# Routed expert feed-forward blocks around causal self-attention for four batches

A Trainium2 kernel in raw Bass, and a series of changes to it. Each change is traced through the code, then its result is given.

schedule() builds one list, ORDER, of timed items, and every engine block walks that list and runs the branches for its own kinds. A feed-forward chunk n goes through the gu banks on tensor, a tanh into hid on scalar, two products on vector, a weighting on gpsimd, and a split into ht_hi and ht_lo, which the "d" matmuls read. Transposes, routing and attention share the three PSUM banks of ra; USE numbers the items, ra_full counts fills and ra_free counts releases per bank. Several buffers, among them parts, stage, ct_hi and ct_lo, lie over the bytes of probs. Semaphore counts written into each branch are the only order between engines.

## The inputs

The reference program's inputs, by name, type and shape:

~~~text
L0_attn_x: float32 [4, 512, 256]
L0_attn_Wq: float32 [256, 256]
L0_attn_bq: float32 [256]
L0_attn_Wk: float32 [256, 256]
L0_attn_bk: float32 [256]
L0_attn_Wv: float32 [256, 256]
L0_attn_bv: float32 [256]
L0_attn_Wo: float32 [256, 256]
L0_attn_bo: float32 [256]
L0_ffn_Wg: float32 [8, 256, 256]
L0_ffn_Wu: float32 [8, 256, 256]
L0_ffn_Wd: float32 [8, 256, 256]
L0_ffn_Wr: float32 [256, 8]
L0_ffn_temperature: float32 [1]
~~~

## The kernel

This version passes the check below. Parts that the changes do not touch are left out, as marked.

~~~python
import concourse.bass as bass
from concourse import mybir
from contextlib import ExitStack
F32 = mybir.dt.float32
F32R = mybir.dt.float32r
BF16 = mybir.dt.bfloat16
I32 = mybir.dt.int32
ALU = mybir.AluOpType
ACT = mybir.ActivationFunctionType
AX = mybir.AxisListType
P = 128
BATCH, T, D = 4, 512, 256
E, F = 8, 256
H = 16
HD = D // H
KT = D // P
FT = F // P
NT = BATCH * T // P
QT = T // P
EPS = 1e-5
GOLD = 0.36787944117144233
LOWER = 0.21231792754821915
UPPER = 0.5
MASKED = -1.0e30
RSQRT_SEED = float(0x5F3759DF)
CB = E * FT
NBLOCK = 2 * BATCH
NCH = NBLOCK * CB
LAG = 2
NG, NA = 3, 3
NHID, NHT = 3, 2
NWB, NWD, NSTAGE, NST = 3, 3, 3, 3
GH = 4
GR = H // GH
HT = T // 2
HM = P // HD
Q_PARTS = (0, 0, 0, 1, 1, 2)
K_PARTS = (0, 1, 2, 0, 1, 0)
KROWS = len(Q_PARTS) * HD
SROWS = KROWS + 2
LAYOUT = [[(0, 0, 0)], [(1, 0, 0)], [(0, 1, 0), (0, 3, 384)], [(1, 1, 0), (1, 3, 384)],
          [(0, 2, 0), (1, 2, 256)]]
WHERE = {(h, j): (k, c) for k, row in enumerate(LAYOUT) for h, j, c in row}
PB = len(LAYOUT)
GB = 2 * PB
MASKS = 3
CONSTS = 9
AHEAD = 7
ROUTE_PIECES = 5
RSTD_PIECES = 4
def f32(ap):
    return ap.bitcast(F32)
class Chain:
    def __init__(self, eng, sem):
        self.eng, self.sem, self.count = eng, sem, 0
    def __call__(self, ins):
        self.count += 1
        ins.then_inc(self.sem, 1)
        self.eng.wait_ge(self.sem, self.count)
def attention_items(b):
# ... lines 61 to 83 left out
    s += [(("gap",), 3.0), (("pv", b, GR - 1), 4.0), (("t1", b, GR - 1), 3.0)]
    s += [(("t2", b, 0), 1.5), (("t2", b, 1), 1.5), (("wo", b, 0), 2.5), (("wo", b, 1), 2.5)]
    return s
def prep_items(q):
    s = [(("rstd", q, k), 0.25 * k) for k in range(RSTD_PIECES)]
    s += [(("ln", q, 0), 1.1), (("ln", q, 1), 1.3), (("xt", q, 0), 1.7), (("xt", q, 1), 2.1), (("z", q), 2.7)]
    s += [(("route", q, k), 3.2 + 0.5 * k) for k in range(ROUTE_PIECES)]
    return s + [(("wt", q), 5.9)]
def schedule():
    at = []
    def put(t, *items):
        at.extend((t, it) for it in items)
    for n in range(NCH):
        put(n, ("g", n, 0))
        put(n + 0.17, ("g", n, 1), ("t", n))
        put(n + 0.34, ("u", n, 0))
        put(n + 0.50, ("u", n, 1), ("h", n))
        for i in range(QT):
            put(n + LAG + 0.66 + 0.08 * i, ("d", n, i))
        put(n + 1.19, ("hi", n))
        put(n + 1.7, ("lo", n))
    for q in range(NBLOCK):
        put(CB * (q + 1) + LAG - 1 + 0.94, ("add", q))
    for e in range(E):
        put(2 * e - 7.5 if e else -20, ("ld", e))
        put(2 * e - 3.0 if e else -8.6, ("sg", e))
        put(2 * e - 2.02 if e else -8.0, ("sd", e))
        put(2 * e - 1.9, ("wds", e))
    for k in range(2):
        put(2 * (E + k) - 7.5, ("la", k))
        put(2 * (E + k) - 3.0, ("sa", k))
    put(-21, ("ldx", 0))
    put(-6.0, ("ldx", 1))
    put(-1.0, ("ldx", 2))
    put(3.0, ("ldx", 3))
    for k in range(RSTD_PIECES):
        put(-9.5, ("rstd", 0, k))
    put(-9.4, ("ln", 0, 0), ("ln", 0, 1))
    put(-9.3, ("xt", 0, 0), ("xt", 0, 1))
    put(-8.3, ("z", 0))
    for k in range(ROUTE_PIECES):
        put(-7.9 + 0.1 * k, ("route", 0, k))
    put(1.15, ("wt", 0))
    wt_at = {0: 1.15}
    for q in range(1, NBLOCK):
        start = CB * (q - 1) + {6: 7.5, 7: 7.8}.get(q, 4.0)
        for it, dt in prep_items(q):
            put(start + dt, it)
        wt_at[q] = start + 5.9
    for n in range(NBLOCK * E):
        put(max(2 * n - 4.0, wt_at[n // E] + 0.05), ("wb", n))
        if n >= E:
            put(2 * n - 2.04, ("wdl", n))
    first, span = 17.95, 21.4
    for b in range(BATCH):
        items = attention_items(b)
        total = sum(w for _, w in items)
        done = 0.0
        for it, w in items:
            put(first + span * (b + done / total) + 0.005, it)
            done += w
    order = [it for _, it in sorted(at, key=lambda x: x[0]) if it[0] != "gap"]
    assert len(set(order)) == len(order)
    return order
RING = ("xt", "z", "wt", "x", "qk", "v", "max", "mt", "exp", "pv", "t1", "t2", "wo")
def build(nc, A, out):
    with ExitStack() as ctx:
        def sb(name, shape, dt=F32):
            return ctx.enter_context(nc.sbuf_tensor(name, shape, dt))
        def sem(name):
            return ctx.enter_context(nc.semaphore(name))
        def bank(name):
            return ctx.enter_context(nc.psum_tensor(name, [P, 512], F32))
        def dram(name, shape, dt):
            return nc.dram_tensor(name, shape, dt, kind="Internal").ap()
        ORDER = schedule()
        USE = {it: k for k, it in enumerate(it for it in ORDER if it[0] in RING)}
# ... lines 161 to 224 left out
        cn = sb("cn", [P, QT, D])
        def over(name, shape, dt, at):
            return nc.alloc_sbuf_tensor_at(name, shape, dt, offset=at)
        x2_hi = over("x2_hi", [P, KT, HT], F32R, cn_at)
        x2_lo = over("x2_lo", [P, KT, HT], F32R, cn_at + 2048)
        stage = [over(f"stage{i}", [P, KT, 3 * D], F32, probs_at + 6144 * i) for i in range(NSTAGE)]
        stage_r = over("stage_r", [P, KT, E], F32, probs_at + 6144 * NSTAGE)
        parts = [over(f"parts{i}", [P, 3, HT], BF16, probs_at + 1536 * i) for i in range(2)]
        ct_hi = [over(f"ct_hi{i}", [P, KT, HT], F32R, probs_at + 6144 + 4096 * i) for i in range(2)]
        ct_lo = [over(f"ct_lo{i}", [P, KT, HT], F32R, probs_at + 8192 + 4096 * i) for i in range(2)]
        rest = over("rest", [P, HT], F32, probs_at + 3072)
        gu = [bank(f"gu{i}") for i in range(NG)]
        dn = [bank(f"dn{i}") for i in range(2)]
        ra = [bank(f"ra{i}") for i in range(NA)]
        wts_dram = dram("wts_rows", (NBLOCK, E, QT, P), F32)
        wd_dram = dram("wd_parts", (E, P, FT * 2 * D), F32)
# ... lines 241 to 283 left out
        out_sem = sem("out_sem")
        def full(it):
            return USE[it] + 1
        def rbank(it):
            return ra[USE[it] % NA]
        def emptied(it):
            return ra_free[USE[it] % NA], USE[it] // NA + 1
        def loads_of(n, ring, first):
            return sum(1 for k in range(first, n + 1) if k % ring == n % ring)
        with nc.Block() as block:
            @block.tensor
            def _(pe):
                mm = nc.tensor.matmul
                def transpose(o, in_):
                    return nc.tensor.transpose(o, in_, ident[:, :])
                pe.wait_ge(consts, CONSTS)
                for it in ORDER:
                    kind = it[0]
                    if kind in RING:
                        o = rbank(it)
                        if USE[it] >= NA:
                            pe.wait_ge(ra_free[USE[it] % NA], USE[it] // NA)
                    if kind in ("g", "u"):
                        n, c = it[1:]
# ... lines 308 to 324 left out
                    if kind == "d":
                        n, i = it[1:]
                        q, k, m, f = n // CB, n % CB, n // FT, n % FT
                        if i == 0:
                            pe.wait_ge(lo_done, n + 1)
                            if f == 0 and q == 0:
                                pe.wait_ge(split_lo, 2 * m + 3)
# ... lines 332 to 343 left out
                    if kind in ("xt", "x"):
# ... lines 345 to 349 left out
                        for i in range(2):
                            for c in range(KT):
                                last = transpose(o[:, (2 * c + i) * P:(2 * c + i + 1) * P],
                                                 xn[m][:, i, c * P:(c + 1) * P])
                        last.then_inc(ra_full, 1)
                    if kind == "z":
                        q = it[1]
# ... lines 357 to 359 left out
                        for i in range(QT):
                            b_, tok = o[:, i * 2 * E:(i + 1) * 2 * E], slice(i * P, (i + 1) * P)
                            for c in range(KT):
                                mm(b_, xt_hi[q % 2][:, c, tok], wr[:, c, :], start=c == 0, stop=False)
                                last = mm(b_, xt_lo[q % 2][:, c, tok], wr[:, c, :], start=False, stop=c == KT - 1)
                        last.then_inc(ra_full, 1)
                    if kind == "wt":
                        pe.wait_ge(wts_done, it[1] + 1)
                        transpose(o[0:QT * E, 0:P], wts[:, :, :].rearrange("p e i -> p (e i)")).then_inc(ra_full, 1)
                    if kind == "qk":
                        b, f, u = it[1:]
# ... lines 371 to 374 left out
                        for c in range(KT):
                            w_hi, w_lo = (wa[:, w, c, s * D + m * P:s * D + (m + 1) * P] for s in range(2))
                            mm(o[:, 0:HT], w_hi, x2_hi[:, c, :], start=c == 0, stop=False)
                            mm(o[:, 0:HT], w_hi, x2_lo[:, c, :], start=False, stop=False)
                            last = mm(o[:, 0:HT], w_lo, x2_hi[:, c, :], start=False, stop=c == KT - 1)
                        last.then_inc(ra_full, 1)
                    if kind in ("v", "wo"):
                        w = 2 if kind == "v" else 3
                        hi, lo = (x2_hi, x2_lo) if kind == "v" else (ct_hi[it[2]], ct_lo[it[2]])
                        if kind == "wo":
                            pe.wait_ge(*emptied(("t2",) + it[1:]))
                        pe.wait_ge(rows_done, 2)
                        for i in range(2):
                            b_, tok = o[:, i * D:(i + 1) * D], slice(i * P, (i + 1) * P)
                            mm(b_, ones[:, :], rows[:, w - 2, :], start=True, stop=False)
                            for c in range(KT):
# ... lines 391 to 393 left out
                                last = mm(b_, lo[:, c, tok], w_hi, start=False, stop=c == KT - 1)
                        last.then_inc(ra_full, 1)
                    if kind == "max":
                        b, g, s = it[1:]
# ... lines 398 to 400 left out
                        mm(o[:, 0:(i + 1) * P], q_st[0:KROWS, G % NST, hh, i * P:(i + 1) * P],
                           k_st[0:KROWS, G % NST, hh, 0:(i + 1) * P], start=True, stop=True).then_inc(ra_full, 1)
                    if kind == "mt":
                        G = it[1] * GR + it[2]
                        pe.wait_ge(*emptied(("max", it[1], it[2], GH * QT - 1)))
                        transpose(o[0:GH * QT, 0:P], mx[G % 2][:, :]).then_inc(ra_full, 1)
                    if kind == "exp":
                        b, g, r = it[1:]
# ... lines 409 to 411 left out
                        for hp, j, c in LAYOUT[r % PB]:
                            hh = 2 * pr + hp
                            last = mm(o[:, c:c + T - j * P], k_st[0:SROWS, G % NST, hh, j * P:(j + 1) * P],
                                      q_st[0:SROWS, G % NST, hh, j * P:T], start=True, stop=True)
                        last.then_inc(ra_full, 1)
                    if kind == "pv":
                        b, g = it[1:]
                        G = b * GR + g
# ... lines 420 to 422 left out
                        for j in range(QT):
                            for hh in range(GH):
                                k, c = WHERE[(hh % 2, j)]
                                last = mm(o[32 * hh:32 * hh + 32, j * P:T], vf[:, j, g * GH + hh, :],
                                          probs[:, hh // 2, k, c:c + T - j * P], start=j == 0, stop=j == QT - 1)
                        last.then_inc(ra_full, 1)
                    if kind == "t1":
                        pe.wait_ge(*emptied(("pv",) + it[1:]))
                        for i in range(QT):
                            last = transpose(o[:, i * P:(i + 1) * P], cx[:, i * P:(i + 1) * P])
                        last.then_inc(ra_full, 1)
                    if kind == "t2":
                        b, p = it[1:]
                        pe.wait_ge(*emptied(("t1", b, GR - 1)))
                        for i in range(2):
                            for c in range(KT):
                                last = transpose(o[:, (2 * c + i) * P:(2 * c + i + 1) * P],
                                                 cn[:, 2 * p + i, c * P:(c + 1) * P])
                        last.then_inc(ra_full, 1)
            @block.scalar
            def _(act):
# ... lines 444 to 453 left out
                def normalise(dst, t):
                    return nc.scalar.activation(dst, x_res[:, t, :], ACT.Identity, scale=rstd[:, t:t + 1],
                                                bias=shift[:, t:t + 1])
                for it in ORDER:
# ... lines 458 to 460 left out
                    if kind in ("xt", "wt", "x", "qk", "v", "mt", "exp", "pv", "t2"):
                        act.wait_ge(ra_full, full(it))
                    if kind == "sg":
                        e = it[1]
# ... lines 465 to 482 left out
                    if kind in ("ln", "aln"):
# ... lines 484 to 488 left out
                        if it in XN_BEFORE:
                            act.wait_ge(ra_full, full(XN_BEFORE[it]))
                        for i in range(2):
                            ins = normalise(xn[m][:, i, :], b * QT + 2 * m + i)
                            ins.then_inc(ln_done if kind == "ln" else aln_done, 1)
                    if kind == "xt":
                        q, m = it[1:]
                        nc.scalar.activation(xt_hi[q % 2][:, :, m * HT:(m + 1) * HT],
                                             o[:, :].rearrange("p (c t) -> p c t", c=KT),
                                             ACT.Copy).then_inc(xhi_done, 1)
                    if kind == "route" and it[2] == 0:
                        act.wait_ge(*emptied(("z", it[1])))
                        act.wait_ge(rows_done, 2)
                        nc.scalar.activation(th[:, :, :], z[:, :, :], ACT.Tanh, scale=half_rt[:, 0:1]).then_inc(th_done, 1)
                    if kind == "route" and it[2] == 1:
                        act.wait_ge(nd_done, it[1] + 1)
                        nc.scalar.activation(texp[:, 0, :, :], ndist[:, :, :], ACT.Tanh, scale=5.0)
                        nc.scalar.activation(texp[:, 1, :, :], ndist[:, :, :], ACT.Tanh,
                                             scale=1.0 / 0.6).then_inc(te_done, 1)
                    if kind == "wt":
                        q = it[1]
                        if q > 0:
                            act.wait_ge(w_st, 16 * q)
                        nc.scalar.activation(wt[:, :], o[0:QT * E, 0:P], ACT.Copy).then_inc(freed, 1)
                    if kind == "t":
                        n = it[1]
                        act.wait_ge(gu_full, 2 * n + 1)
                        if n >= NHID:
                            act.wait_ge(lo_done, n - NHID + 1)
                        nc.scalar.activation(hid[n % NHID][:, :], gu[2 * n % NG][:, :], ACT.Tanh,
                                             scale=0.5).then_inc(tanh_done, 1)
                    if kind == "hi":
                        n = it[1]
                        act.wait_ge(hw_done, n + 1)
                        if n >= NHT:
                            act.wait_ge(down_done, n - NHT + 1)
                        nc.scalar.activation(ht_hi[n % NHT][:, :], hid[n % NHID][:, :], ACT.Copy).then_inc(hi_done, 1)
                    if kind == "x":
                        b, f = it[1:]
                        if f == 1:
                            act.wait_ge(ra_full, full(("v", b, 0)))
                        if f == 0 and b > 0:
                            act.wait_ge(ra_full, full(("t2", b - 1, 1)))
                        nc.scalar.activation(x2_hi[:, :, :], o[:, :].rearrange("p (c t) -> p c t", c=KT),
                                             ACT.Copy).then_inc(x2hi_done, 1)
                    if kind == "qk":
                        b, f, u = it[1:]
                        k, bias = b * 8 + f * 4 + u, (bq, bk)[u % 2]
                        if k >= 2:
                            act.wait_ge(qk_st[k % 2], 16 * (k // 2))
                        if b > 0 and f == 0 and u < 2:
                            act.wait_ge(ra_full, full(("pv", b - 1, GR - 1)))
                        nc.scalar.activation(parts[k % 2][:, 0, :], o[:, 0:HT], ACT.Identity,
                                             bias=bias[:, u // 2:u // 2 + 1]).then_inc(qk_h, 1)
# ... lines 543 to 547 left out
                    if kind == "v":
                        b, f = it[1:]
                        act.wait_ge(consts, CONSTS)
                        if b > 0:
                            act.wait_ge(ra_full, full(("pv", b - 1, GR - 1)))
                        ins = nc.scalar.activation(vf[:, 2 * f:2 * f + 2, :, 0:HD],
                                                   o[:, :].rearrange("p (i h c) -> p i h c", i=2, c=HD), ACT.Copy)
                        ins.then_inc(freed, 1)
                    if kind == "mt":
                        G = it[1] * GR + it[2]
# ... lines 558 to 561 left out
                        if G >= NST:
                            act.wait_ge(ra_full, full(("exp", (G - NST) // GR, (G - NST) % GR, GB - 1)))
                        for c in range(2):
                            act.dma_start(q_st[KROWS + c:KROWS + c + 1, G % NST, :, :].rearrange("a h t -> a (h t)"),
                                          mp[:, c, :]).then_inc(mx_ld[G % NST], 16)
                    if kind == "exp":
                        b, g, r = it[1:]
                        if r == 0 and g == 0:
                            for i in range(2):
                                act.wait_ge(qk_st[i], 16 * (4 * b + 4))
                        if r == 0 and b + g > 0:
                            prev = ("pv", b, g - 1) if g else ("pv", b - 1, GR - 1)
                            act.wait_ge(ra_full, full(prev))
                        nc.scalar.activation(probs[:, r // PB, r % PB, :], o[:, :], ACT.Exp,
                                             scale=HD ** -0.5).then_inc(freed, 1)
                    if kind == "pv":
                        b, g = it[1:]
                        if b + g > 0:
                            act.wait_ge(ra_full, full(("t1", b, g - 1) if g else ("t1", b - 1, GR - 1)))
                        nc.scalar.activation(cx[:, :], o[:, :], ACT.Copy).then_inc(freed, 1)
                    if kind == "t2":
                        b, p = it[1:]
                        nc.scalar.activation(ct_hi[p][:, :, :], o[:, :].rearrange("p (c t) -> p c t", c=KT),
                                             ACT.Copy).then_inc(chi_done, 1)
            @block.vector
            def _(dve):
                link = Chain(dve, own)
                a3 = (slice(None),) * 3
                def wide(ap):
                    return ap.unsqueeze(2).to_broadcast([P, QT, E])
# ... lines 592 to 614 left out
                def best(vals):
                    link(nc.vector.tensor_reduce(out=top[:, :], in_=vals, axis=AX.X, op=ALU.max))
                    link(nc.vector.tensor_tensor(eq[a3], vals, wide(top[:, :]), ALU.is_equal))
                    link(nc.vector.tensor_tensor(eq[a3], eq[a3], rev[a3], ALU.mult))
                    link(nc.vector.tensor_reduce(out=top[:, :], in_=eq[a3], axis=AX.X, op=ALU.max))
                def route_piece(q, k):
                    if k == 0:
                        dve.wait_ge(th_done, q + 1)
                        link(nc.vector.tensor_scalar(inh[a3], th[a3], 0.5, 0.5, ALU.mult, ALU.add))
                        link(nc.vector.tensor_scalar(zone[a3], inh[a3], UPPER, None, ALU.is_le))
                        link(nc.vector.scalar_tensor_tensor(out=zone[a3], in0=inh[a3], scalar=LOWER, in1=zone[a3],
                                                            op0=ALU.is_ge, op1=ALU.mult))
                        link(nc.vector.tensor_scalar(inh[a3], inh[a3], GOLD, None, ALU.subtract))
                        nc.vector.scalar_tensor_tensor(out=ndist[a3], in0=inh[a3], scalar=-1.0, in1=inh[a3],
                                                       op0=ALU.mult, op1=ALU.min).then_inc(nd_done, 1)
                        dve.wait_ge(nd_done, q + 1)
                    if k == 1:
                        best(ndist[a3])
                        link(nc.vector.tensor_tensor(pick[a3], rev[a3], wide(top[:, :]), ALU.is_equal))
                        link(nc.vector.scalar_tensor_tensor(out=second[a3], in0=pick[a3], scalar=MASKED, in1=ndist[a3],
                                                            op0=ALU.mult, op1=ALU.add))
                    if k == 2:
                        best(second[a3])
                        link(nc.vector.tensor_tensor(eq[a3], rev[a3], wide(top[:, :]), ALU.is_equal))
                        link(nc.vector.tensor_tensor(pick[a3], pick[a3], eq[a3], ALU.add))
                    if k == 3:
                        dve.wait_ge(te_done, q + 1)
                        nc.vector.tensor_scalar(rnum[:, :, :, :], texp[:, :, :, :], 1.0, None, ALU.add)
                        link(nc.vector.tensor_scalar(rden[:, :, :, :], texp[:, :, :, :], -1.0, 1.0, ALU.mult, ALU.add))
                        link(nc.vector.reciprocal(rden[:, :, :, :], rden[:, :, :, :]))
                        link(nc.vector.tensor_tensor(rnum[:, :, :, :], rnum[:, :, :, :], rden[:, :, :, :], ALU.mult))
                        nc.vector.tensor_tensor(zone[a3], rnum[:, 0, :, :], zone[a3], ALU.mult)
                        link(nc.vector.tensor_tensor(pick[a3], rnum[:, 1, :, :], pick[a3], ALU.mult))
                        nc.vector.tensor_reduce(out=sums[:, 0, :], in_=zone[a3], axis=AX.X, op=ALU.add)
                        link(nc.vector.tensor_reduce(out=sums[:, 1, :], in_=pick[a3], axis=AX.X, op=ALU.add))
                    if k == 4:
                        link(nc.vector.tensor_scalar(sums[:, 1, :], sums[:, 1, :], 1e-8, None, ALU.max))
                        link(nc.vector.reciprocal(sums[:, 1, :], sums[:, 1, :]))
                        link(nc.vector.scalar_tensor_tensor(out=sums[:, 2, :], in0=sums[:, 0, :], scalar=1e-8,
                                                            in1=sums[:, 1, :], op0=ALU.is_lt, op1=ALU.mult))
                        link(nc.vector.tensor_tensor(pick[a3], pick[a3], wide(sums[:, 2, :]), ALU.mult))
                        link(nc.vector.tensor_tensor(zone[a3], zone[a3], pick[a3], ALU.add))
                        link(nc.vector.tensor_reduce(out=sums[:, 3, :], in_=zone[a3], axis=AX.X, op=ALU.add))
                        link(nc.vector.tensor_scalar(sums[:, 3, :], sums[:, 3, :], 1e-8, None, ALU.max))
                        link(nc.vector.reciprocal(sums[:, 3, :], sums[:, 3, :]))
                        if q > 0:
                            dve.wait_ge(ra_full, full(("wt", q - 1)))
                        nc.vector.scalar_tensor_tensor(out=wts[:, :, :].rearrange("p e i -> p i e"), in0=zone[a3],
                                                       scalar=0.25, in1=wide(sums[:, 3, :]), op0=ALU.mult,
                                                       op1=ALU.mult).then_inc(wts_done, 1)
                dve.wait_ge(split_hi, 1)
                nc.vector.tensor_tensor(wr[:, :, E:2 * E], stage_r[:, :, :], f32(wr[:, :, 0:E]),
                                        ALU.subtract).then_inc(split_lo, 1)
                dve.wait_ge(split_hi, 2)
                dve.wait_ge(consts, CONSTS)
# ... lines 670 to 673 left out
                for it in ORDER:
# ... lines 675 to 677 left out
                    if kind == "sg":
                        e = it[1]
                        dve.wait_ge(split_hi, 2 * e + 3)
                        nc.vector.tensor_tensor(wgu_lo[:, e, :, :], stage[e % NSTAGE][:, :, 0:2 * F],
                                                f32(wgu_hi[:, e, :, :]), ALU.subtract).then_inc(split_lo, 1)
                    if kind == "sd":
                        e = it[1]
                        dve.wait_ge(split_hi, 2 * e + 4)
                        nc.vector.tensor_tensor(wd[e % NWD][:, :, D:2 * D], stage[e % NSTAGE][:, :, 2 * F:2 * F + D],
                                                f32(wd[e % NWD][:, :, 0:D]), ALU.subtract).then_inc(split_lo, 1)
                    if kind == "sa":
                        k = it[1]
# ... lines 690 to 695 left out
                    if kind in ("rstd", "arstd"):
# ... lines 697 to 700 left out
                        if k == 0 and kind == "rstd" and q >= BATCH:
                            dve.wait_ge(*emptied(("wo", b, 0)))
                            dve.wait_ge(*emptied(("wo", b, 1)))
                        if k == 0 and kind == "arstd":
                            dve.wait_ge(x_done, 2 * b + 2)
                        ins = rstd_piece(b, k)
                        if ins is not None:
                            ins.then_inc(st_done if kind == "rstd" else ast_done, 1)
                    if kind == "xt":
                        q, m = it[1:]
                        half = slice(m * HT, (m + 1) * HT)
                        dve.wait_ge(xhi_done, 2 * q + m + 1)
                        nc.vector.tensor_tensor(xt_lo[q % 2][:, :, half], o[:, :].rearrange("p (c t) -> p c t", c=KT),
                                                f32(xt_hi[q % 2][:, :, half]), ALU.subtract).then_inc(freed, 1)
                    if kind == "z":
                        dve.wait_ge(ra_full, full(it))
                        nc.vector.tensor_reduce(out=z[a3], in_=o[:, 0:QT * 2 * E].rearrange("p (i s e) -> p i e s", i=QT, s=2),
                                                axis=AX.X, op=ALU.add).then_inc(freed, 1)
                    if kind == "route":
                        route_piece(*it[1:])
                    if kind == "t":
                        n = it[1]
                        tb = hid[n % NHID][:, :]
                        dve.wait_ge(tanh_done, n + 1)
                        nc.vector.scalar_tensor_tensor(out=tb, in0=tb, scalar=1.0, in1=gu[2 * n % NG][:, :], op0=ALU.add,
                                                       op1=ALU.mult).then_inc(gu_free, 1)
                    if kind == "h":
                        n = it[1]
                        tb = hid[n % NHID][:, :]
                        dve.wait_ge(gu_full, 2 * n + 2)
                        dve.wait_ge(gu_free, 2 * n + 1)
                        nc.vector.tensor_tensor(tb, tb, gu[(2 * n + 1) % NG][:, :], ALU.mult).then_inc(gu_free, 1)
                    if kind == "lo":
                        n = it[1]
                        dve.wait_ge(hi_done, n + 1)
                        nc.vector.tensor_tensor(ht_lo[n % NHT][:, :], hid[n % NHID][:, :], f32(ht_hi[n % NHT][:, :]),
                                                ALU.subtract).then_inc(lo_done, 1)
                    if kind == "add":
                        q = it[1]
                        b = q % BATCH
                        dve.wait_ge(down_done, CB * (q + 1))
                        for m in range(2):
                            xt = x_res[:, b * QT + 2 * m:b * QT + 2 * m + 2, :].rearrange("p i d -> p (i d)")
                            nc.vector.tensor_tensor(xt, dn[m][:, :], xt, ALU.add).then_inc(x_done, 1)
                    if kind == "x":
                        b, f = it[1:]
                        dve.wait_ge(x2hi_done, 2 * b + f + 1)
                        nc.vector.tensor_tensor(x2_lo[:, :, :], o[:, :].rearrange("p (c t) -> p c t", c=KT),
                                                f32(x2_hi[:, :, :]), ALU.subtract).then_inc(freed, 1)
                    if kind == "qk":
                        b, f, u = it[1:]
# ... lines 752 to 755 left out
                        nc.vector.scalar_tensor_tensor(out=rest[:, :], in0=o[:, 0:HT], scalar=bias[:, u // 2:u // 2 + 1],
                                                       in1=parts[k % 2][:, 0, :], op0=ALU.add,
                                                       op1=ALU.subtract).then_inc(freed, 1)
                    if kind == "ql":
                        b, f, u = it[1:]
                        k = b * 8 + f * 4 + u
                        dve.wait_ge(qk_m, k + 1)
                        nc.vector.tensor_tensor(parts[k % 2][:, 2, :], rest[:, :], parts[k % 2][:, 1, :],
                                                ALU.subtract).then_inc(qk_l, 1)
                    if kind == "max":
                        b, g, s = it[1:]
                        w = (s % QT + 1) * P
                        dve.wait_ge(ra_full, full(it))
                        nc.vector.tensor_tensor_reduce(out=junk[:, USE[it] % NA, 0:w], in0=o[:, 0:w], in1=mask[:, T - w:T], scale=1.0,
                                                       scalar=-3.0e38, op0=ALU.add, op1=ALU.max,
                                                       accum_out=mx[(b * GR + g) % 2][:, s:s + 1]).then_inc(freed, 1)
                    if kind == "mt":
                        dve.wait_ge(mh_done, it[1] * GR + it[2] + 1)
                        nc.vector.tensor_tensor(mp[:, 1, :], o[0:GH * QT, 0:P], mp[:, 0, :], ALU.subtract).then_inc(freed, 1)
                    if kind == "t1":
                        b, g = it[1:]
                        heads = o[:, :].rearrange("p (n c) -> p n c", c=2 * HD)
                        dve.wait_ge(ra_full, full(it))
                        link(nc.vector.reciprocal(rec[:, :], heads[:, :, HD]))
                        nc.vector.tensor_tensor(
                            cn[:, :, g * GH * HD:(g + 1) * GH * HD].rearrange("p i (h f) -> p i h f", f=HD),
                            o[:, :].rearrange("p (i h c) -> p i h c", i=QT, c=2 * HD)[:, :, :, 0:HD],
                            rec[:, :].rearrange("p (i h) -> p i h", i=QT).unsqueeze(3).to_broadcast([P, QT, GH, HD]),
                            ALU.mult).then_inc(freed, 1)
                    if kind == "t2":
                        dve.wait_ge(chi_done, 2 * it[1] + it[2] + 1)
                        nc.vector.tensor_tensor(ct_lo[it[2]][:, :, :], o[:, :].rearrange("p (c t) -> p c t", c=KT),
                                                f32(ct_hi[it[2]][:, :, :]), ALU.subtract).then_inc(freed, 1)
                    if kind == "wo":
                        b, p = it[1:]
                        xt = x_res[:, b * QT + 2 * p:b * QT + 2 * p + 2, :].rearrange("p i d -> p (i d)")
                        dve.wait_ge(ra_full, full(it))
                        nc.vector.tensor_tensor(xt, o[:, :], xt, ALU.add).then_inc(freed, 1)
            @block.gpsimd
            def _(pool):
                chain = Chain(pool, consts)
                chain(nc.gpsimd.memset(ident[:, :], 0.0))
                chain(nc.gpsimd.affine_select(out=ident[:, :], in_=ident[:, :], compare_op=ALU.not_equal, fill=1.0, base=0,
                                              pattern=[[-1, P]], channel_multiplier=1))
                chain(nc.gpsimd.memset(ones_f[:, :], 1.0))
                chain(nc.gpsimd.iota(sel[:, :], pattern=[[0, 1]], base=0, channel_multiplier=-1,
                                     allow_small_or_imprecise_dtypes=True))
                chain(nc.gpsimd.iota(rev[:, :, :], pattern=[[0, QT], [-1, E]], base=E, channel_multiplier=0,
                                     allow_small_or_imprecise_dtypes=True))
                chain(nc.gpsimd.memset(mask[:, :], 0.0))
                chain(nc.gpsimd.affine_select(out=mask[:, T - P:T], in_=mask[:, T - P:T], compare_op=ALU.is_ge, fill=MASKED,
                                              base=0, pattern=[[-1, P]], channel_multiplier=1))
                chain(nc.gpsimd.memset(vf[:, :, :, HD:2 * HD], 1.0))
                chain(nc.gpsimd.memset(k_st[KROWS:SROWS, :, :, :], -1.0))
                assert chain.count == CONSTS
                def keep_causal(view, n):
                    nc.gpsimd.affine_select(out=view, in_=view, compare_op=ALU.is_ge, fill=0.0, base=0,
                                            pattern=[[0, n], [1, P]], channel_multiplier=-1).then_inc(mk_done, 1)
                for it in ORDER:
                    kind = it[0]
                    if kind == "hi":
                        n = it[1]
                        m = n // FT
                        tb = hid[n % NHID][:, :]
                        pool.wait_ge(gu_free, 2 * n + 2)
                        pool.wait_ge(wb_ld[m % NWB], 16 * (m // NWB + 1))
                        nc.gpsimd.tensor_tensor(tb, tb, wb[m % NWB][:, :], ALU.mult).then_inc(hw_done, 1)
                    if kind == "exp" and it[3] % PB == PB - 1:
                        pr = it[3] // PB
                        pool.wait_ge(*emptied(it))
                        keep_causal(probs[:, pr, :, 0:P], 5)
                        keep_causal(probs[:, pr, 2:4, 3 * P:4 * P], 2)
                        keep_causal(probs[:, pr, 4:5, 2 * P:3 * P], 1)
            @block.sync
            def _(sp):
                for it in ORDER:
# ... lines 832 to 877 left out
                    if kind == "ql":
# ... lines 879 to 881 left out
                        sp.dma_start(qk_dram[b, u, :, :, f * HT:(f + 1) * HT].rearrange("c p t -> p c t"),
                                     parts[k % 2][:, :, :]).then_inc(qk_st[k % 2], 16)
                    if kind == "st":
                        b, g = it[1:]
                        G, m = b * GR + g, g // 2
                        for i in range(2):
                            sp.wait_ge(qk_st[i], 16 * (4 * b + 3 + m))
                        if G >= NST:
                            sp.wait_ge(ra_full, full(("exp", (G - NST) // GR, (G - NST) % GR, GB - 1)))
                        for w, (stack, parts_of) in enumerate(((q_st, Q_PARTS), (k_st, K_PARTS))):
                            for j, part in enumerate(parts_of):
# ... lines 893 to 903 left out
def kernel(**inputs):
# ... lines 905 to 907 left out
    def raw(name):
        return np.asarray(inputs["L0_" + name])
    def row(name):
        return np.ascontiguousarray(np.broadcast_to(raw(name)[None, :], (P, raw(name).shape[0])))
# ... lines 912 to 927 left out
    A = {n: nc.dram_tensor("in_" + n, a.shape, mybir.dt.from_np(a.dtype), kind="ExternalInput").ap()
         for n, a in arrays.items()}
    out = nc.dram_tensor("out_x", (BATCH * T, D), F32, kind="ExternalOutput").ap()
# ... lines 931 to 934 left out
~~~

## The check

Each version is built for the chip and then run in the instruction-level simulator with its race detector on. The run must end, and the outputs must be finite and agree with the reference within bounds. A version can fail by a data race (a PSUM bank conflict among them), a semaphore race, a deadlock, NaN or inf, wrong values, a read of memory that it has not written, or a refusal by the build. The simulator fills memory that was never written with NaN and refuses most reads of bytes that still belong to an earlier tile.

## Change 1, to the kernel above

This one passes the check and is taken as given; a later change starts from it.

~~~diff
--- before.py
+++ after.py
@@ -101,7 +101,7 @@
         for i in range(QT):
             put(n + LAG + 0.66 + 0.08 * i, ("d", n, i))
         put(n + 1.19, ("hi", n))
-        put(n + 1.7, ("lo", n))
+        put(n + 1.2, ("lo", n))
     for q in range(NBLOCK):
         put(CB * (q + 1) + LAG - 1 + 0.94, ("add", q))
     for e in range(E):
@@ -230,8 +230,8 @@
         stage = [over(f"stage{i}", [P, KT, 3 * D], F32, probs_at + 6144 * i) for i in range(NSTAGE)]
         stage_r = over("stage_r", [P, KT, E], F32, probs_at + 6144 * NSTAGE)
         parts = [over(f"parts{i}", [P, 3, HT], BF16, probs_at + 1536 * i) for i in range(2)]
-        ct_hi = [over(f"ct_hi{i}", [P, KT, HT], F32R, probs_at + 6144 + 4096 * i) for i in range(2)]
-        ct_lo = [over(f"ct_lo{i}", [P, KT, HT], F32R, probs_at + 8192 + 4096 * i) for i in range(2)]
+        ct_hi = over("ct_hi", [P, KT, HT], F32R, probs_at + 6144)
+        ct_lo = over("ct_lo", [P, KT, HT], F32R, probs_at + 8192)
         rest = over("rest", [P, HT], F32, probs_at + 3072)
         gu = [bank(f"gu{i}") for i in range(NG)]
         dn = [bank(f"dn{i}") for i in range(2)]
@@ -380,7 +380,7 @@
                         last.then_inc(ra_full, 1)
                     if kind in ("v", "wo"):
                         w = 2 if kind == "v" else 3
-                        hi, lo = (x2_hi, x2_lo) if kind == "v" else (ct_hi[it[2]], ct_lo[it[2]])
+                        hi, lo = (x2_hi, x2_lo) if kind == "v" else (ct_hi, ct_lo)
                         if kind == "wo":
                             pe.wait_ge(*emptied(("t2",) + it[1:]))
                         pe.wait_ge(rows_done, 2)
@@ -581,7 +581,11 @@
                         nc.scalar.activation(cx[:, :], o[:, :], ACT.Copy).then_inc(freed, 1)
                     if kind == "t2":
                         b, p = it[1:]
-                        nc.scalar.activation(ct_hi[p][:, :, :], o[:, :].rearrange("p (c t) -> p c t", c=KT),
+                        if p == 1:
+                            act.wait_ge(ra_full, full(("wo", b, 0)))
+                        if p == 0 and b > 0:
+                            act.wait_ge(ra_full, full(("wo", b - 1, 1)))
+                        nc.scalar.activation(ct_hi[:, :, :], o[:, :].rearrange("p (c t) -> p c t", c=KT),
                                              ACT.Copy).then_inc(chi_done, 1)
             @block.vector
             def _(dve):
@@ -628,12 +632,12 @@
                         nc.vector.scalar_tensor_tensor(out=ndist[a3], in0=inh[a3], scalar=-1.0, in1=inh[a3],
                                                        op0=ALU.mult, op1=ALU.min).then_inc(nd_done, 1)
                         dve.wait_ge(nd_done, q + 1)
-                    if k == 1:
+                    if k == 2:
                         best(ndist[a3])
                         link(nc.vector.tensor_tensor(pick[a3], rev[a3], wide(top[:, :]), ALU.is_equal))
                         link(nc.vector.scalar_tensor_tensor(out=second[a3], in0=pick[a3], scalar=MASKED, in1=ndist[a3],
                                                             op0=ALU.mult, op1=ALU.add))
-                    if k == 2:
+                    if k == 3:
                         best(second[a3])
                         link(nc.vector.tensor_tensor(eq[a3], rev[a3], wide(top[:, :]), ALU.is_equal))
                         link(nc.vector.tensor_tensor(pick[a3], pick[a3], eq[a3], ALU.add))
@@ -730,11 +734,6 @@
                         dve.wait_ge(gu_full, 2 * n + 2)
                         dve.wait_ge(gu_free, 2 * n + 1)
                         nc.vector.tensor_tensor(tb, tb, gu[(2 * n + 1) % NG][:, :], ALU.mult).then_inc(gu_free, 1)
-                    if kind == "lo":
-                        n = it[1]
-                        dve.wait_ge(hi_done, n + 1)
-                        nc.vector.tensor_tensor(ht_lo[n % NHT][:, :], hid[n % NHID][:, :], f32(ht_hi[n % NHT][:, :]),
-                                                ALU.subtract).then_inc(lo_done, 1)
                     if kind == "add":
                         q = it[1]
                         b = q % BATCH
@@ -784,8 +783,8 @@
                             ALU.mult).then_inc(freed, 1)
                     if kind == "t2":
                         dve.wait_ge(chi_done, 2 * it[1] + it[2] + 1)
-                        nc.vector.tensor_tensor(ct_lo[it[2]][:, :, :], o[:, :].rearrange("p (c t) -> p c t", c=KT),
-                                                f32(ct_hi[it[2]][:, :, :]), ALU.subtract).then_inc(freed, 1)
+                        nc.vector.tensor_tensor(ct_lo[:, :, :], o[:, :].rearrange("p (c t) -> p c t", c=KT),
+                                                f32(ct_hi[:, :, :]), ALU.subtract).then_inc(freed, 1)
                     if kind == "wo":
                         b, p = it[1:]
                         xt = x_res[:, b * QT + 2 * p:b * QT + 2 * p + 2, :].rearrange("p i d -> p (i d)")
@@ -820,6 +819,11 @@
                         pool.wait_ge(gu_free, 2 * n + 2)
                         pool.wait_ge(wb_ld[m % NWB], 16 * (m // NWB + 1))
                         nc.gpsimd.tensor_tensor(tb, tb, wb[m % NWB][:, :], ALU.mult).then_inc(hw_done, 1)
+                    if kind == "lo":
+                        n = it[1]
+                        pool.wait_ge(hi_done, n + 1)
+                        nc.gpsimd.tensor_tensor(ht_lo[n % NHT][:, :], hid[n % NHID][:, :], f32(ht_hi[n % NHT][:, :]),
+                                                ALU.subtract).then_inc(lo_done, 1)
                     if kind == "exp" and it[3] % PB == PB - 1:
                         pr = it[3] // PB
                         pool.wait_ge(*emptied(it))
~~~

## Change 2, to the kernel above

~~~diff
--- before.py
+++ after.py
@@ -101,7 +101,7 @@
         for i in range(QT):
             put(n + LAG + 0.66 + 0.08 * i, ("d", n, i))
         put(n + 1.19, ("hi", n))
-        put(n + 1.7, ("lo", n))
+        put(n + 1.2, ("lo", n))
     for q in range(NBLOCK):
         put(CB * (q + 1) + LAG - 1 + 0.94, ("add", q))
     for e in range(E):
@@ -730,11 +730,6 @@
                         dve.wait_ge(gu_full, 2 * n + 2)
                         dve.wait_ge(gu_free, 2 * n + 1)
                         nc.vector.tensor_tensor(tb, tb, gu[(2 * n + 1) % NG][:, :], ALU.mult).then_inc(gu_free, 1)
-                    if kind == "lo":
-                        n = it[1]
-                        dve.wait_ge(hi_done, n + 1)
-                        nc.vector.tensor_tensor(ht_lo[n % NHT][:, :], hid[n % NHID][:, :], f32(ht_hi[n % NHT][:, :]),
-                                                ALU.subtract).then_inc(lo_done, 1)
                     if kind == "add":
                         q = it[1]
                         b = q % BATCH
@@ -820,6 +815,11 @@
                         pool.wait_ge(gu_free, 2 * n + 2)
                         pool.wait_ge(wb_ld[m % NWB], 16 * (m // NWB + 1))
                         nc.gpsimd.tensor_tensor(tb, tb, wb[m % NWB][:, :], ALU.mult).then_inc(hw_done, 1)
+                    if kind == "lo":
+                        n = it[1]
+                        pool.wait_ge(hi_done, n + 1)
+                        nc.gpsimd.tensor_tensor(ht_lo[n % NHT][:, :], hid[n % NHID][:, :], f32(ht_hi[n % NHT][:, :]),
+                                                ALU.subtract).then_inc(lo_done, 1)
                     if kind == "exp" and it[3] % PB == PB - 1:
                         pr = it[3] // PB
                         pool.wait_ge(*emptied(it))
~~~

The change moves the "lo" subtraction that writes ht_lo from the vector block to the gpsimd block and schedules it at n + 1.2 instead of n + 1.7. Two things are to be checked: whether the wait on hi_done in the gpsimd queue can always be met by work that does not stand behind it, and whether lo_done still guards every reuse of hid and ht_lo.

In ORDER "lo" of chunk n stands at n + 1.2, just behind "hi" at n + 1.19. Scalar's "hi" raises hi_done after `act.wait_ge(hw_done, n + 1)` and, from chunk 2, after down_done n - 1. The first comes from gpsimd's own multiply, which is queued ahead of `pool.wait_ge(hi_done, n + 1)`. The second comes from the "d" items of chunk n - 2, at n + 0.66 to n + 0.90. Those wait for lo_done n - 1, raised by an earlier gpsimd "lo". Nothing hi_done needs stands behind the wait.

One branch raises lo_done once per chunk. The Trainium skill's GPSIMD Engine Reference says an instruction completes only when all eight cores are done, and each core works through its queue in order, so n + 1 covers chunks 0 to n.

hid[n % 3] is next written by "t" of chunk n + 3, which waits for lo_done n + 1. ht_lo[n % 2] is next written by "lo" of n + 2, behind hi_done n + 3, which scalar raises only after down_done n + 1. Both reuses are ordered.

Verdict: it passes the check.

Result: the version passed the check.

## Change 3, to the kernel above

~~~diff
--- before.py
+++ after.py
@@ -500,7 +500,7 @@
                         act.wait_ge(*emptied(("z", it[1])))
                         act.wait_ge(rows_done, 2)
                         nc.scalar.activation(th[:, :, :], z[:, :, :], ACT.Tanh, scale=half_rt[:, 0:1]).then_inc(th_done, 1)
-                    if kind == "route" and it[2] == 1:
+                    if kind == "route" and it[2] == 2:
                         act.wait_ge(nd_done, it[1] + 1)
                         nc.scalar.activation(texp[:, 0, :, :], ndist[:, :, :], ACT.Tanh, scale=5.0)
                         nc.scalar.activation(texp[:, 1, :, :], ndist[:, :, :], ACT.Tanh,
@@ -566,9 +566,6 @@
                                           mp[:, c, :]).then_inc(mx_ld[G % NST], 16)
                     if kind == "exp":
                         b, g, r = it[1:]
-                        if r == 0 and g == 0:
-                            for i in range(2):
-                                act.wait_ge(qk_st[i], 16 * (4 * b + 4))
                         if r == 0 and b + g > 0:
                             prev = ("pv", b, g - 1) if g else ("pv", b - 1, GR - 1)
                             act.wait_ge(ra_full, full(prev))
~~~

The change issues the two texp activations at route item 2 instead of 1 and removes the qk_st waits before the first "exp" activation of each batch. Two things are to be checked: whether te_done is raised from a current ndist before route_piece reaches k == 3, and whether every store that reads parts has finished before "exp" writes probs over the same bytes.

Scalar's texp activations wait for nd_done q + 1, which vector raises in its k == 0 block, two route items earlier. The second activation raises te_done at route item 2, and vector waits for it at k == 3. Vector rewrites ndist only at k == 0 of the next block, behind that wait. The first place holds.

`parts[0]` starts at probs_at and takes 3 * 256 * 2 = 1536 bytes. "exp" with r = 0 writes `probs[:, r // PB, r % PB, :]`, the start of the same region. Batch 0 has eight "qk" items, k = 0 to 7, so `qk_st[0]` reaches 64 only after the store of k = 6.

The removed loop asked for that 64. Scalar's own wait at k = 6 is 16 * 3 = 48. "st" of group 0, which fills the q_st and k_st slots that group's "exp" matmuls read, waits for 16 * (0 + 3 + 0) = 48. The `prev` wait is skipped at b + g = 0. The Trainium skill's page "DMA: Bandwidth & Descriptors" says only the full count shows a DMA done, so "exp" writes probs while the fourth store may still read parts[0].

Verdict: it fails with a data race.

Result: the version failed with a data race.

~~~text
RaceCondition: Single-core race (core 0)
WRITE(probs) without proper synchronization with prior op READ(parts0_55) that updates qk_st0 to 64, but this WRITE only waited on qk_st0 >= 48. The prior op is SDMA packets on HWDGE queue of SP (qSPDynamicHW) engines 0,1,2,3,4,5,6,7,8,9,10,11,12,13,14,15 (#89 on engine 0).
Prior Instruction I-11130 :  SP DMACopy wait:S[qk_l]>=7 out=[dt.bfloat16@qk_parts_set+393472:[[512, 128], [65536, 3], [1, 256]]] in=[dt.bfloat16@parts0_55_set:[[768, 128], [256, 3], [1, 256]]] queue=qSPDynamicHW mode=Copy oob_is_err=True cce_op=AluOpType.bypass single_packet=False ant_dge_precooked=True  update:S[qk_st0]+=16
[cut]
~~~

## Change 4, on top of change 1

~~~diff
--- before.py
+++ after.py
@@ -87,7 +87,7 @@
 def prep_items(q):
     s = [(("rstd", q, k), 0.25 * k) for k in range(RSTD_PIECES)]
     s += [(("ln", q, 0), 1.1), (("ln", q, 1), 1.3), (("xt", q, 0), 1.7), (("xt", q, 1), 2.1), (("z", q), 2.7)]
-    s += [(("route", q, k), 3.2 + 0.5 * k) for k in range(ROUTE_PIECES)]
+    s += [(("route", q, k), 3.2 + 0.4 * k) for k in range(ROUTE_PIECES)]
     return s + [(("wt", q), 5.9)]
 def schedule():
     at = []
@@ -500,7 +500,7 @@
                         act.wait_ge(*emptied(("z", it[1])))
                         act.wait_ge(rows_done, 2)
                         nc.scalar.activation(th[:, :, :], z[:, :, :], ACT.Tanh, scale=half_rt[:, 0:1]).then_inc(th_done, 1)
-                    if kind == "route" and it[2] == 1:
+                    if kind == "route" and it[2] == 2:
                         act.wait_ge(nd_done, it[1] + 1)
                         nc.scalar.activation(texp[:, 0, :, :], ndist[:, :, :], ACT.Tanh, scale=5.0)
                         nc.scalar.activation(texp[:, 1, :, :], ndist[:, :, :], ACT.Tanh,
@@ -632,12 +632,12 @@
                         nc.vector.scalar_tensor_tensor(out=ndist[a3], in0=inh[a3], scalar=-1.0, in1=inh[a3],
                                                        op0=ALU.mult, op1=ALU.min).then_inc(nd_done, 1)
                         dve.wait_ge(nd_done, q + 1)
-                    if k == 2:
+                    if k == 1:
                         best(ndist[a3])
                         link(nc.vector.tensor_tensor(pick[a3], rev[a3], wide(top[:, :]), ALU.is_equal))
                         link(nc.vector.scalar_tensor_tensor(out=second[a3], in0=pick[a3], scalar=MASKED, in1=ndist[a3],
                                                             op0=ALU.mult, op1=ALU.add))
-                    if k == 3:
+                    if k == 2:
                         best(second[a3])
                         link(nc.vector.tensor_tensor(eq[a3], rev[a3], wide(top[:, :]), ALU.is_equal))
                         link(nc.vector.tensor_tensor(pick[a3], pick[a3], eq[a3], ALU.add))
~~~

The change spaces the route items of prep_items by 0.4, issues the texp activations at route item 2, and returns two blocks of route_piece to k == 1 and k == 2. Two things are to be checked: whether te_done can be raised before vector waits for it at k == 3 without a circular wait, and whether the new ORDER keeps the ring banks and their ra_free waits satisfiable.

Vector's k == 0 waits for th_done from scalar's route item 0 and raises nd_done. Scalar's item 2, at start + 4.0, waits for nd_done q + 1 and raises te_done. Vector's k == 3, at start + 4.4, waits for it. Block 0 keeps its own times, -7.7 and -7.6. Each wait names work at an earlier item or, for th_done, at the same item, where scalar does not wait for any route work of vector's in that block, so no circle forms. Between them, k == 1 reads ndist behind `dve.wait_ge(nd_done, q + 1)` and writes pick and second. k == 2 adds the second choice into pick before k == 3 multiplies it. ndist is rewritten only by the next block, behind the te_done wait.

"route" is not in RING and no ring item moves, so every USE number, bank and ra_free threshold equals that of the version it starts from. Tensor has no "route" branch, and its queue is unchanged. The one route result it waits for is wts_done at "wt", start + 5.9; item 4 moves from 5.2 to 4.8, which is earlier. Item 4's own wait, `full(("wt", q - 1))`, looks far back: for block 2, 9.9 against 24.8.

Verdict: it passes the check.

Result: the version passed the check.
